# A change to a kernel

A Trainium2 kernel in Tile for eight cores. Each change is traced through the code before it is run; then its result is given, and at the end why.

## The inputs

From the reference program:

~~~python
kernel_name = 'mk_macaron_d1_jaxref_r8_7b8864'
_drawn_inputs = setup_float32
def setup_float32(seed: int=0):
    np.random.seed(seed)
    _w = jnp.asarray
    def _L0_attn_setup():
        import jax, jax.numpy as jnp
        import numpy as np
        B, S, E, H, G = (2, 256, 256, 16, 4)
        D = E // H
        key = jax.random.key(0)
        ks = jax.random.split(key, 7)
        scale = 1.0 / np.sqrt(E)
        x = jax.random.normal(ks[0], (B, S, E), dtype=jnp.float32)
        Wq = jax.random.normal(ks[1], (H, E, D), dtype=jnp.float32) * scale
        bq = jax.random.normal(ks[2], (H, D), dtype=jnp.float32) * 0.02
        Wk = jax.random.normal(ks[3], (G, E, D), dtype=jnp.float32) * scale
        bk = jax.random.normal(ks[4], (G, D), dtype=jnp.float32) * 0.02
        Wv = jax.random.normal(ks[5], (G, E, D), dtype=jnp.float32) * scale
        bv = jax.random.normal(ks[6], (G, D), dtype=jnp.float32) * 0.02
        return {'x': x, 'Wq': Wq, 'bq': bq, 'Wk': Wk, 'bk': bk, 'Wv': Wv, 'bv': bv}
    _L0_attn_in = _L0_attn_setup()
    def _L0_ffn_setup():
        import jax, jax.numpy as jnp
        import numpy as np
        H, I, E = (256, 512, 8)
        B, S = (2, 256)
        key = jax.random.key(0)
        ks = jax.random.split(key, 5)
        scale = 0.02
        return {'hidden_states': jax.random.normal(ks[0], (B, S, H), dtype=jnp.float32), 'router_w': jax.random.normal(ks[1], (H, E), dtype=jnp.float32) * scale, 'gate_w': jax.random.normal(ks[2], (E, H, I), dtype=jnp.float32) * scale, 'up_w': jax.random.normal(ks[3], (E, H, I), dtype=jnp.float32) * scale, 'down_w': jax.random.normal(ks[4], (E, I, H), dtype=jnp.float32) * scale}
    _L0_ffn_in = _L0_ffn_setup()
    _d = {'L0_attn_x': _L0_attn_in['x'], 'L0_attn_Wq': _L0_attn_in['Wq'], 'L0_attn_bq': _L0_attn_in['bq'], 'L0_attn_Wk': _L0_attn_in['Wk'], 'L0_attn_bk': _L0_attn_in['bk'], 'L0_attn_Wv': _L0_attn_in['Wv'], 'L0_attn_bv': _L0_attn_in['bv'], 'L0_ffn_router_w': _L0_ffn_in['router_w'], 'L0_ffn_gate_w': _L0_ffn_in['gate_w'], 'L0_ffn_up_w': _L0_ffn_in['up_w'], 'L0_ffn_down_w': _L0_ffn_in['down_w']}
    _x0 = _d['L0_attn_x']
    _d['L0_attn_x'] = jax.random.normal(jax.random.fold_in(jax.random.key(0), 1), (8, 256, 256), dtype=_x0.dtype)
    del _x0
    return _d
def setup_float32(seed=0):
    import zlib
    import numpy as np
    out = dict(_drawn_inputs(seed))
    spreads = {}
    factors = {'L0_attn_bq': 8.0,
     'L0_attn_bk': 8.0,
     'L0_ffn_router_w': 4.376,
     'L0_ffn_gate_w': 4.08,
     'L0_ffn_up_w': 4.045,
     'L0_ffn_down_w': 4.043}
    for name, (base, spread) in spreads.items():
        noise = np.random.default_rng([zlib.crc32(name.encode()), seed]).standard_normal(out[name].shape)
        drawn = base * np.exp(spread * noise) if base else spread * noise
        out[name] = jnp.asarray(drawn.astype(out[name].dtype))
    for name, factor in factors.items():
        out[name] = (out[name] * factor).astype(out[name].dtype)
    return out
def setup_inputs():
    return {k: jnp.asarray(v).astype(jnp.bfloat16) for k, v in setup_float32(0).items()}
~~~

## The kernel

This version passes the check below. Parts that the changes do not touch are left out, as marked.

~~~python
import concourse.bass as bass
from concourse import mybir
from concourse.libnrt import ArmIdentity, get_dma_mask_from_physical
from concourse.replica_groups import get_hbm_peer
F32 = mybir.dt.float32
F16 = mybir.dt.float16
BF = mybir.dt.bfloat16
U32 = mybir.dt.uint32
I32 = mybir.dt.int32
A = mybir.AluOpType
ACT = mybir.ActivationFunctionType
AX = mybir.AxisListType
E = mybir.EngineType
P = 128
CAP = 64
DEPTH = 4
NE = 8
def input_shard_spec():
    half = ("hbm", None, None)
    return {
        "L0_attn_x": (("core_a", "core_b", "hbm"), None, None),
        "L0_ffn_gate_w": half,
        "L0_ffn_up_w": half,
        "L0_ffn_down_w": half,
    }
def kernel(tc, ins, outs):
# ... lines 27 to 31 left out
    ) as pp:
        def pa(dt=F32, n=512, name="pa"):
            return pp.tile([P, n], dt, name=name, tag="pa", bufs=4)
        def pl(k, name="pl"):
            return pp.tile([P, 512], F32, name=name, tag=f"pl{k}", bufs=1)
        x0 = wp.tile([P, 2, 256], BF, name="x0")
        nc.sync.dma_start(out=x0[:], in_=x_d[0].rearrange("(t p) h -> p t h", p=P))
        rwb = wp.tile([P, 2, NE], BF, name="rwb")
        nc.scalar.dma_start(out=rwb[:], in_=ins["L0_ffn_router_w"].rearrange("(j p) e -> p j e", j=2))
        gate = [wp.tile([P, 4, 2, 512], BF, name=f"gate{k}") for k in range(2)]
        up = [wp.tile([P, 4, 2, 512], BF, name=f"up{k}") for k in range(2)]
        down = [wp.tile([P, 4, 4, 256], BF, name=f"down{k}") for k in range(2)]
        sync_dep = mybir.DependencyInfo(mybir.DependencyClass.Sync, mybir.DependencyReason.DATA)
        loads = []
        def load(out, in_):
            d = nc.sync.dma_start(out=out, in_=in_)
            if len(loads) >= DEPTH:
                tc.add_manual_dep(d.ins, loads[-DEPTH].ins.name, sync_dep, reason="pace")
            loads.append(d)
        for kind, i in ("g0", "u0", "g1", "u1", "g2", "u2", "d0", "d1", "g3", "u3", "d2", "d3"):
            i = int(i)
            if kind == "d":
                load(down[0][:, i], ins["L0_ffn_down_w"][i].rearrange("(c p) h -> p c h", p=P))
            else:
                w, src = (gate, "L0_ffn_gate_w") if kind == "g" else (up, "L0_ffn_up_w")
                load(w[0][:, i], ins[src][i].rearrange("(p j) i -> p j i", j=2))
        wqc = wp.tile([P, 16, 2, 16], BF, name="wqc")
        wkc = wp.tile([P, 4, 2, 16], BF, name="wkc")
        wv = wp.tile([P, 4, 2, 16], BF, name="wv")
# ... lines 61 to 63 left out
        bq4 = wp.tile([P, 4, 32], BF, name="bq4")
        bvr = wp.tile([P, 64], BF, name="bvr")
        onesf = wp.tile([P, P], F32, name="onesf")
        nc.vector.memset(onesf[:], 1.0)
        zer = wp.tile([P, 512], F16, name="zer")
        nc.vector.memset(zer[:], 0.0)
        mones = wp.tile([P, P], BF, name="mones")
        nc.vector.memset(mones[:], -1.0 / 256.0)
        ones16 = wp.tile([P, 256], F16, name="ones16")
        nc.vector.memset(ones16[:], 1.0)
        big16 = wp.tile([P, P], F16, name="big16")
        nc.gpsimd.memset(big16[:], 64.0)
        mhalf = wp.tile([P, 1], F32, name="mhalf")
        nc.gpsimd.memset(mhalf[:], -0.5)
        epst = wp.tile([P, 1], F32, name="epst")
        nc.vector.memset(epst[:], 1e-5)
        def diag(dt, name):
            t = wp.tile([P, P], dt, name=name)
            nc.gpsimd.affine_select(
                out=t[:], in_=onesf[:], pattern=[[-1, P]], compare_op=A.is_equal, fill=0.0, base=0, channel_multiplier=1
            )
            return t
        idb = diag(BF, "idb")
        tri = wp.tile([P, P], F16, name="tri")
# ... lines 88 to 90 left out
        iota8 = wp.tile([P, NE], F32, name="iota8")
# ... lines 92 to 94 left out
        off8 = wp.tile([P, NE], F16, name="off8")
# ... lines 96 to 98 left out
        iota_l = wp.tile([P, 12, CAP], F16, name="iota_l")
# ... lines 100 to 109 left out
        iota = wp.tile([P, NE, CAP], F16, name="iota")
# ... lines 111 to 113 left out
        far = wp.tile([P, 4, P], BF, name="far")
        nc.gpsimd.memset(far[:], 0.0)
        nc.gpsimd.affine_select(
            out=far[:], in_=far[:], pattern=[[0, 4], [1, P]], compare_op=A.is_ge, fill=-1e30, base=0,
            channel_multiplier=-1,
        )
        tsel = wp.tile([P, 4, P], F16, name="tsel")
# ... lines 121 to 128 left out
        wq = wp.tile([P, 2, 4, 4, 32], BF, name="wq")
        wk = wp.tile([P, 2, 4, 32], BF, name="wk")
        nc.gpsimd.memset(wq[:], 0.0)
        nc.gpsimd.memset(wk[:], 0.0)
        kbd = wp.tile([P, 4, 256], F16, name="kbd")
        nc.gpsimd.memset(kbd[:], 0.0)
        vau = wp.tile([P, 2, 4, 17], F16, name="vau")
        nc.gpsimd.memset(vau[:], 1.0)
        def pad_attention_weights():
            for j in range(2):
                nc.gpsimd.tensor_copy(
                    out=wq[:, j, :, :, 0:16], in_=wqc[:].rearrange("p (g t) j d -> p j t g d", t=4)[:, j]
                )
                nc.gpsimd.tensor_copy(out=wk[:, j, :, 0:16], in_=wkc[:, :, j])
        rwf = wp.tile([P, 2, NE], F32, name="rwf")
        rwh = wp.tile([P, 2, NE], BF, name="rwh")
        rwl = wp.tile([P, 2, NE], BF, name="rwl")
        def prepare_router(between):
            ncs_ps = pa(name="ncs_ps")
            for j in range(2):
                nc.tensor.matmul(ncs_ps[:, 0:NE], lhsT=mones[:], rhs=rwb[:, j], start=j == 0, stop=j == 1)
            nc.vector.tensor_tensor(
                out=rwf[:], in0=rwb[:], in1=ncs_ps[:, 0:NE].unsqueeze(1).to_broadcast([P, 2, NE]), op=A.add
            )
            between()
            nc.vector.tensor_copy(out=rwh[:], in_=rwf[:])
            nc.vector.tensor_tensor(out=rwl[:], in0=rwf[:], in1=rwh[:], op=A.subtract)
        class Norm:
            def __init__(self, tag=""):
                self.st = sp.tile([P, 2, 6], F32, name=tag + "st")
                self.mv = sp.tile([P, 2, 2], F32, name=tag + "mv")
                self.lnv = sp.tile([P, 2], F32, name=tag + "lnv")
                self.rstd = sp.tile([P, 2], F32, name=tag + "rstd")
                self.xn = sp.tile([P, 2, 256], F16, name=tag + "xn")
            def bn(self, x, t):
                nc.vector.bn_stats(out=self.st[:, t], in_=x[:, t])
            def aggr(self, t):
                nc.vector.bn_aggr(out=self.mv[:, t], in_=self.st[:, t])
            def stats(self, x, t):
                self.bn(x, t)
                self.aggr(t)
            def scale(self, lo, hi):
                nc.scalar.activation(out=self.lnv[:, lo:hi], in_=self.mv[:, lo:hi, 1], func=ACT.Ln, bias=epst[:])
                nc.scalar.activation(out=self.rstd[:, lo:hi], in_=self.lnv[:, lo:hi], func=ACT.Exp, scale=-0.5)
            def scale_pool(self, t):
                vpe = sp.tile([P, 1], F32, name="vpe")
                nc.gpsimd.tensor_scalar(
                    out=vpe[:], in0=self.mv[:, t, 1:2], scalar1=1e-5, scalar2=None, op0=A.add
                )
                nc.gpsimd.tensor_tensor(out=self.rstd[:, t : t + 1], in0=vpe[:], in1=mhalf[:], op=A.pow)
            def on_pool(self, x, t):
                nc.gpsimd.tensor_scalar(
                    out=self.xn[:, t], in0=x[:, t], scalar1=self.mv[:, t, 0:1], scalar2=self.rstd[:, t : t + 1],
                    op0=A.subtract, op1=A.mult,
                )
            def on_dve(self, x, t):
                nc.vector.tensor_scalar(
                    out=self.xn[:, t], in0=x[:, t], scalar1=self.mv[:, t, 0:1], scalar2=self.rstd[:, t : t + 1],
                    op0=A.subtract, op1=A.mult,
                )
        def warm(wm, n, cols=512):
            for _ in range(n):
                nc.tensor.matmul(wm[:, 0:cols], lhsT=zer[:, 0:P], rhs=zer[:, 0:cols], start=True, stop=True)
        class Route:
            def __init__(self, x, xdt, ident, rws, nrm, tag=""):
                self.x, self.xdt, self.ident, self.rws, self.nrm = x, xdt, ident, rws, nrm
                self.xT = sp.tile([P, 2, 2, P], xdt, name=tag + "xT")
                self.mx = sp.tile([P, 2], F32, name=tag + "mx")
                self.n = sp.tile([P, 2], F32, name=tag + "n")
                self.m8 = sp.tile([P, 2, 8], F32, name=tag + "m8")
                self.ix = sp.tile([P, 2, 8], U32, name=tag + "ix")
                self.oh = sp.tile([P, 2, NE], F16, name=tag + "oh")
                self.cj = sp.tile([P, 2, NE], F32, name=tag + "cj")
                self.code = sp.tile([P, 2], F32, name=tag + "code")
                self.disp = sp.tile([P, 2, NE * CAP], F16, name=tag + "disp")
                self.dT = sp.tile([P, 2, 4, P], F16, name=tag + "dT")
                self.lg, self.cd, self.xs_ps = {}, {}, {}
            def room(self, lo, hi, ps=None):
                n = hi - lo
                ps = ps or pa(name="rt_ps")
                self.lg[lo] = ps[:, 0 : n * NE].rearrange("p (t e) -> p t e", t=n)
                self.cd[lo] = ps[:, 256 : 256 + n * NE].rearrange("p (t e) -> p t e", t=n)
            def transpose(self, t, ps, on_act):
                v = ps[:].bitcast(self.xdt)[:, 0:256].rearrange("p (j n) -> p j n", j=2)
                for j in range(2):
                    nc.tensor.transpose(v[:, j], self.x[:, t, j * P : (j + 1) * P], self.ident[:])
                if on_act:
                    nc.scalar.copy(out=self.xT[:, t], in_=v)
                else:
                    nc.vector.tensor_copy(out=self.xT[:, t], in_=v)
            def transpose_half(self, t, j, ps, copy):
                v = ps[:].bitcast(self.xdt)[:, 0:P]
                nc.tensor.transpose(v, self.x[:, t, j * P : (j + 1) * P], self.ident[:])
                copy(out=self.xT[:, t, j], in_=v)
            def logits(self, lo, hi, halves=(0, 1)):
                terms = [(j, rw) for j in halves for rw in self.rws]
                for t in range(lo, hi):
                    for i, (j, rw) in enumerate(terms):
                        nc.tensor.matmul(
                            self.lg[lo][:, t - lo], lhsT=self.xT[:, t, j], rhs=rw[:, j], start=i == 0 and j == 0,
                            stop=i == len(terms) - 1 and j == 1,
                        )
            def pick(self, lo, hi):
                for _ in self.picking(lo, hi):
                    pass
            def picking(self, lo, hi):
                n = hi - lo
                nc.vector.tensor_reduce(out=self.mx[:, lo:hi], in_=self.lg[lo], axis=AX.X, op=A.max)
                yield
                nc.vector.tensor_tensor(
                    out=self.oh[:, lo:hi], in0=self.lg[lo], in1=self.mx[:, lo:hi].unsqueeze(2).to_broadcast([P, n, NE]),
                    op=A.is_equal,
                )
                yield
            def pick_first(self, lo, hi):
                for t in range(lo, hi):
                    nc.vector.max(out=self.m8[:, t], in_=self.lg[lo][:, t - lo])
                    nc.vector.max_index(out=self.ix[:, t], in_max=self.m8[:, t], in_values=self.lg[lo][:, t - lo])
                nc.vector.tensor_tensor(
                    out=self.oh[:, lo:hi], in0=iota8[:].unsqueeze(1).to_broadcast([P, hi - lo, NE]),
                    in1=self.ix[:, lo:hi, 0:1].to_broadcast([P, hi - lo, NE]), op=A.is_equal,
                )
                nc.vector.tensor_copy(out=self.mx[:, lo:hi], in_=self.m8[:, lo:hi, 0])
            def tied(self, out):
                nc.vector.tensor_reduce(out=self.n[:], in_=self.oh[:], axis=AX.X, op=A.add)
                nc.gpsimd.tensor_scalar(
                    out=out, in0=self.n[:], scalar1=1.0, scalar2=0.0, op0=A.is_equal, op1=A.is_equal
                )
            def rank(self, lo, hi):
                for t in range(lo, hi):
                    cd = self.cd[lo][:, t - lo]
                    nc.tensor.matmul(cd, lhsT=ones16[:, 0:P], rhs=off8[:], start=True, stop=False)
                    for u in range(t):
                        nc.tensor.matmul(cd, lhsT=ones16[:, 0:P], rhs=self.oh[:, u], start=False, stop=False)
                    nc.tensor.matmul(cd, lhsT=tri[:], rhs=self.oh[:, t], start=False, stop=True)
            def codes(self, lo, hi):
                for t in range(lo, hi):
                    nc.vector.tensor_tensor_reduce(
                        out=self.cj[:, t], in0=self.cd[lo][:, t - lo], in1=self.oh[:, t], scale=1.0, scalar=0.0, op0=A.mult,
                        op1=A.add, accum_out=self.code[:, t : t + 1],
                    )
            def dispatch(self, t, lo, hi):
                nc.vector.tensor_scalar(
                    out=self.disp[:, t, lo:hi], in0=iota[:].rearrange("p e c -> p (e c)")[:, lo:hi],
                    scalar1=self.code[:, t : t + 1], scalar2=None, op0=A.is_equal,
                )
            def slots(self, hf, dst, act):
                lo, hi = hf * 256, hf * 256 + 256
                for t in range(2):
                    self.slots_part(hf, t, lo, hi)
                self.slots_out(hf, 0, dst[:], act)
            def slots_part(self, b, t, lo, hi):
                if t == 0:
                    self.xs_ps[b] = [pl(2 * b + j, name=f"xs_ps{j}") for j in range(2)]
                for j in range(2):
                    nc.tensor.matmul(
                        self.xs_ps[b][j][:, 0 : hi - lo], lhsT=self.nrm.xn[:, t, bass.ds(j, P, step=2)],
                        rhs=self.disp[:, t, lo:hi], start=t == 0, stop=t == 1,
                    )
            def slots_out(self, b, at, dst, act):
                for j in range(2):
                    ps = self.xs_ps[b][j][:, at : at + dst.shape[-1]]
                    if j in act:
                        nc.scalar.copy(out=dst[:, j], in_=ps)
                    else:
                        nc.vector.tensor_copy(out=dst[:, j], in_=ps)
            def back(self, t, on_act, ps=None):
                ps = ps or pa(F16, 1024, name="dT_ps")
                v = ps[:, 0:512].rearrange("p (k n) -> p k n", k=4)
                for k in range(4):
                    nc.tensor.transpose(v[:, k], self.disp[:, t, k * P : (k + 1) * P], id16[:])
                if on_act:
                    nc.scalar.copy(out=self.dT[:, t], in_=v)
                else:
                    nc.vector.tensor_copy(out=self.dT[:, t], in_=v)
            def prob(self):
                mlg = sp.tile([P, 2], F32, name="mlg")
                nc.vector.tensor_tensor(out=mlg[:], in0=self.mx[:], in1=self.nrm.rstd[:], op=A.mult)
                th = sp.tile([P, 2], F32, name="th")
                nc.scalar.activation(out=th[:], in_=mlg[:], func=ACT.Tanh, scale=0.5)
                self.sc = sp.tile([P, 2], F32, name="sc")
                nc.vector.tensor_scalar(out=self.sc[:], in0=th[:], scalar1=1.0, scalar2=0.25, op0=A.add, op1=A.mult)
        def gate_up(i, src, col, ps=None, h=None):
            gu_ps = ps or pa(name="gu_ps")
            gu = gu_ps[:].rearrange("p (k m c) -> p k m c", k=2, m=4)
            for k, w in ((0, gate), (1, up)):
                for m in range(4):
                    for j in range(2):
# ... lines 317 to 320 left out
            sg = sp.tile([P, 4, CAP], F32, name="sg", bufs=3)
            nc.scalar.activation(out=sg[:], in_=gu[:, 0], func=ACT.Silu)
            h = h or sp.tile([P, 4, CAP], F16, name="h", bufs=8)
            nc.vector.tensor_tensor(out=h[:], in0=sg[:], in1=gu[:, 1], op=A.mult)
            return h
        def ffn_down(k, dst, on_act, pairs):
            y_ps = pl(k, name=f"y_ps{k}")
            for c in range(4):
                for r, i, h in pairs:
                    nc.tensor.matmul(
                        y_ps[CAP * r : CAP * (r + 1), 0:256], lhsT=h[:, c], rhs=down[i // 4][:, i % 4, c], start=c == 0,
                        stop=c == 3,
                    )
            if on_act:
                nc.scalar.copy(out=dst[:], in_=y_ps[:, 0:256])
            else:
                nc.vector.tensor_copy(out=dst[:], in_=y_ps[:, 0:256])
        def unpermute(rt, slots, first, last, o_ps=None, order=None):
            o_ps = o_ps or [pa(name="o_ps") for t in range(2)]
            for k, t in order or [(k, t) for k in slots for t in range(2)]:
                nc.tensor.matmul(
                    o_ps[t][:, 0:256], lhsT=rt.dT[:, t, k], rhs=slots[k][:], start=k == first, stop=k == last
                )
            return o_ps
        def combine(rt, o_ps, xo, t):
            nc.vector.scalar_tensor_tensor(
                out=xo[:, t], in0=o_ps[t][:, 0:256], scalar=rt.sc[:, t : t + 1], in1=rt.x[:, t], op0=A.mult, op1=A.add
            )
        def first_ffn(x, xo):
            wm = pa(name="wm")
            warm(wm, 4)
            nrm = Norm()
            rt = Route(x, BF, idb, (rwh, rwl), nrm)
# ... lines 354 to 360 left out
            nc.scalar.preload_act_table_set("silu_and_others")
            warm(wm, 2, 256)
            rt.logits(0, 2)
            warm(wm, 3, 256)
            rt.pick(0, 2)
            nrm.on_dve(x, 0)
            nrm.on_dve(x, 1)
            rt.rank(0, 2)
            warm(wm, 2)
            rt.codes(0, 2)
            xs = [sp.tile([P, 2, 256], F16, name=f"xs{hf}") for hf in range(2)]
            for t in range(2):
                rt.dispatch(t, 256, 512)
            rt.slots(1, xs[1], (0, 1))
            to_peer((xr[:], xs[1][:], cc.sems[0]))
            cc.wait_inc(cc.sems[0], 16, acquire=[xr[:]])
            for t in range(2):
                rt.dispatch(t, 0, 256)
            rt.slots(0, xs[0], (0,))
            ys = [sp.tile([P, 256], F16, name=f"ys{k}") for k in range(4)]
# ... lines 381 to 384 left out
            rt.back(1, False)
            g0 = gate_up(0, xr, 0)
            g1 = gate_up(1, xr, 1)
            g2 = gate_up(2, xr, 2)
            g3 = gate_up(3, xr, 3)
            ffn_down(2, ys[2], True, [(0, 0, g0), (1, 1, g1)])
            to_peer((yr[0][:], ys[2][:], cc.sems[1]))
            h3 = gate_up(3, xs[0], 3)
            ffn_down(3, ys[3], True, [(0, 2, g2), (1, 3, g3)])
            to_peer((yr[1][:], ys[3][:], cc.sems[2]))
            ffn_down(0, ys[0], True, [(0, 0, h0), (1, 1, h1)])
            rt.prob()
# ... lines 397 to 399 left out
            for i in range(2):
                cc.wait_inc(cc.sems[1 + i], 16, acquire=[yr[i][:]])
                unpermute(rt, {2 + i: yr[i]}, 0, 1, o_ps)
            unpermute(rt, {1: ys[1]}, 0, 1, o_ps)
            return rt, o_ps
        class Wide:
            def __init__(self):
                self.rz = [wp.tile([P, 16], F32, name=f"rz{t}") for t in range(2)]
                self.bad = wp.tile([P, 36], F16, name="bad")
                self.most = wp.tile([1, 3], I32, name="most")
            def sums(self, t):
                c = sp.tile([P, 16], F32, name="rzc")
                nc.gpsimd.tensor_scalar(
                    out=c[:], in0=self.rz[t][:], scalar1=1.0 / 60000.0, scalar2=512.0, op0=A.max, op1=A.min
                )
                d = sp.tile([P, 16], F32, name="rzd")
                nc.gpsimd.tensor_tensor(out=d[:], in0=c[:], in1=self.rz[t][:], op=A.subtract)
                nc.gpsimd.tensor_scalar(out=self.bad[:, t * 16 : (t + 1) * 16], in0=d[:], scalar1=0.0, scalar2=0.0, op0=A.is_equal, op1=A.is_equal)
            def count(self, ps, rt1, rt2):
                self.ps = ps
                for lo, rt in ((0, rt1), (NE + 36, rt2)):
                    for t in range(2):
                        nc.tensor.matmul(
                            ps[:, lo : lo + NE], lhsT=ones16[:, 0:P], rhs=rt.oh[:, t], start=t == 0, stop=t == 1
                        )
                nc.tensor.matmul(ps[:, NE : NE + 36], lhsT=big16[:], rhs=self.bad[:], start=True, stop=True)
            def reduce(self):
                ps, n = self.ps, NE + 36
                nc.vector.tensor_reduce(out=self.most[:, 1:2], in_=ps[0:1, 0:n], axis=AX.X, op=A.max)
                nc.vector.tensor_reduce(out=self.most[:, 2:3], in_=ps[0:1, n : n + NE], axis=AX.X, op=A.max)
                nc.vector.tensor_tensor(
                    out=self.most[:, 0:1], in0=self.most[:, 1:2], in1=self.most[:, 2:3], op=A.max
                )
            def load(self, k):
                return nc.values_load(self.most[0:1, k : k + 1], min_val=0, max_val=16384)
        def more_slots(rt, xo, rounds):
            with tc.For_i(0, rounds, 1):
                nc.vector.tensor_scalar(out=rt.code[:], in0=rt.code[:], scalar1=float(-CAP), scalar2=None, op0=A.add)
                xs = [sp.tile([P, 2, 256], F16, name=f"mxs{hf}") for hf in range(2)]
                ys = [sp.tile([P, 256], F16, name=f"mys{k}") for k in range(4)]
# ... lines 440 to 444 left out
                for k in range(4):
                    hs = []
                    for i in (2 * k, 2 * k + 1):
                        h = sp.tile([P, 4, CAP], F16, name=f"mh{i % 2}")
# ... lines 449 to 455 left out
        def wide_path(xs, xo):
            x = wp.tile([P, 2, 256], F32, name="wx")
            xnT = wp.tile([P, 2, 256], F16, name="wxnT")
            negm = wp.tile([P, P], F32, name="negm")
# ... lines 460 to 478 left out
            def ffn():
# ... lines 480 to 486 left out
                oh = sp.tile([P, 2, 12], F32, name="ohw")
# ... lines 488 to 493 left out
                w = sp.tile([P, 2, NE], F32, name="ww")
                for t in range(2):
                    nc.gpsimd.tensor_copy(out=w[:, t], in_=oh[:, t, bass.ds(nc.gpsimd.snap((pid_pool % 2) * 4), NE)])
                for hf in range(2):
                    with tc.For_i(0, 4, 1) as i:
                        h = sp.tile([P, 4, 256], F16, name="wh")
                        for m in range(0, 4, 2):
                            gu = [pl(k, name="wgu") for k in range(2)]
                            for k, ww in enumerate((gate[hf], up[hf])):
                                for n in range(2):
                                    for j in range(2):
# ... lines 505 to 509 left out
                            sg = sp.tile([P, 512], F32, name="wsg")
# ... lines 511 to 514 left out
                        for t in range(2):
                            y = pl(2 + t, name="wy")
                            for c in range(4):
                                nc.tensor.matmul(
                                    y[:, 0:256], lhsT=h[:, c, t * P : (t + 1) * P], rhs=down[hf][:, bass.ds(i, 1), c],
                                    start=c == 0, stop=c == 3,
                                )
# ... lines 522 to 525 left out
            def attention():
                norm()
                with tc.For_i(0, 4, 1) as g:
# ... lines 529 to 540 left out
                    kT = sp.tile([16, 256], F32, name="wkT")
                    nc.scalar.copy(out=kT[:], in_=kv[0:16, 0:256])
                    v = sp.tile([P, 2, 16], F16, name="wvv")
                    nc.scalar.copy(out=v[:], in_=kv[:, 256:288].rearrange("p (n d) -> p n d", n=2))
                    with tc.For_i(0, 4, 1) as t:
# ... lines 546 to 556 left out
                        qT = sp.tile([16, 256], F32, name="wqT")
                        nc.scalar.copy(out=qT[:], in_=q_ps[0:16, 0:256])
                        for n in range(2):
# ... lines 560 to 564 left out
                            s = sp.tile([P, 256], F32, name="wsc")
# ... lines 566 to 570 left out
                            nm = sp.tile([P, 2], F32, name="wnm")
# ... lines 572 to 575 left out
                            pr = sp.tile([P, 256], F16, name="wpr")
                            z = sp.tile([P, 2], F32, name="wz")
# ... lines 578 to 585 left out
                            pT = sp.tile([P, 256], F16, name="wpT")
# ... lines 587 to 599 left out
                with tc.If(layer == 0):
                    attention()
            nc.vector.tensor_copy(out=xo[:], in_=x[:])
        def middle(rt1, o_ps, x, xo, rt2):
            nrm, nrm2 = Norm(), rt2.nrm
            wm = pa(name="wm")
            q_ps = [[pl(2 * n + b, name=f"q_ps{2 * n + b}") for b in range(2)] for n in range(2)]
            qv = [[q[:, 0:256].rearrange("p (t n) -> p t n", t=2) for q in qs] for qs in q_ps]
            kv = []
            xnT = sp.tile([P, 2, 256], F16, name="xnT")
            qT = sp.tile([P, 2, 4, P], F16, name="qT")
            kT = sp.tile([P, 2, P], F16, name="kT")
            tv = {}
            def biases(n):
                for b in range(2):
                    nc.tensor.matmul(
                        qv[n][b], lhsT=bq4[:].rearrange("p g d -> p (g d)"), rhs=tsel[:, 2 * b : 2 * b + 2], start=True,
                        stop=False,
                    )
            def turn(t):
                tp = pa(F16, 1024, name="tp")
                tv[t] = tp[:, 0:256].rearrange("p (j n) -> p j n", j=2)
                for j in range(2):
                    nc.tensor.transpose(tv[t][:, j], nrm.xn[:, t, bass.ds(j, P, step=2)], id16[:])
            def turned(t, copy):
                copy(out=xnT[:, :, t * P : (t + 1) * P], in_=tv[t])
            def project_q(n):
                cols = slice(n * P, (n + 1) * P)
                for t in (0, 1, 2, 3) if n else (2, 3, 0, 1):
                    for j in range(2):
                        nc.tensor.matmul(
                            qv[n][t // 2][:, t % 2], lhsT=wq[:, j, t].rearrange("p g d -> p (g d)"), rhs=xnT[:, j, cols],
                            start=False, stop=t % 2 == 1 and j == 1,
                        )
            def project_k(n):
                cols = slice(n * P, (n + 1) * P)
                ps = pa(name="kv_ps")
                kv.append((ps[:, 0:P], q_ps[0][n][:, 256:320].rearrange("p (g d) -> p g d", g=4)))
                for j in range(2):
                    nc.tensor.matmul(
                        kv[n][0], lhsT=wk[:, j].rearrange("p g d -> p (g d)"), rhs=xnT[:, j, cols], start=j == 0, stop=j == 1
                    )
            def project_v(n):
                cols = slice(n * P, (n + 1) * P)
                nc.tensor.matmul(kv[n][1], lhsT=ones16[:, 0:P], rhs=bvr[:], start=True, stop=False)
                for j in range(2):
                    nc.tensor.matmul(kv[n][1], lhsT=xnT[:, j, cols], rhs=wv[:, :, j], start=False, stop=j == 1)
            def queries(n, copies):
                for b, copy in copies:
                    copy(out=qT[:, n, 2 * b : 2 * b + 2], in_=qv[n][b])
            def k_block(g, n):
                nc.vector.tensor_copy(
                    out=kbd[32 * g : 32 * g + 32, g, n * P : (n + 1) * P], in_=kT[32 * g : 32 * g + 32, n]
                )
            def key(n, g, copy):
                copy(out=kbd[32 * g : 32 * g + 32, g, n * P : (n + 1) * P], in_=kv[n][0][32 * g : 32 * g + 32])
            def keys(n):
                nc.vector.tensor_copy(out=kT[:, n], in_=kv[n][0])
            def values(n):
                nc.vector.tensor_copy(out=vau[:, n, :, 0:16], in_=kv[n][1])
            sps = {}
            def room(g, kt, qt):
                sps[g, kt, qt] = s = pa(name="s")
                nc.tensor.matmul(s[:], lhsT=idb[:], rhs=far[:].rearrange("p t n -> p (t n)"), start=True, stop=False)
            def score(g, kt, qt, mask=False, parts=1):
                if mask and (g, kt, qt) not in sps:
                    room(g, kt, qt)
                if not mask:
                    sps[g, kt, qt] = pa(name="s")
                for i in range(parts):
                    t = slice(i * 4 // parts, (i + 1) * 4 // parts)
                    nc.tensor.matmul(
                        sps[g, kt, qt][:].rearrange("p (t n) -> p t n", t=4)[:, t], lhsT=kbd[:, g, kt * P : (kt + 1) * P],
                        rhs=qT[:, qt, t], start=not mask, stop=True,
                    )
            def soften(g, kt, qt):
                p = sp.tile([P, 4, P], F16, name="p", bufs=6)
                nc.scalar.activation(
                    out=p[:].rearrange("p t n -> p (t n)"), in_=sps[g, kt, qt][:], func=ACT.Exp, scale=0.25
                )
                return p
            def causal(p):
                nc.gpsimd.affine_select(
                    out=p[:], in_=p[:], pattern=[[0, 4], [1, P]], compare_op=A.is_ge, fill=0.0, base=0,
                    channel_multiplier=-1,
                )
            rz = wide.rz
            tmp = [sp.tile([P, 16, 16], F32, name=f"tmp{t}") for t in range(2)]
            def finish(t, src, lo, hi):
                ov = src.rearrange("p (h d) -> p h d", d=17)
                c = slice(lo * 16, hi * 16)
                nc.vector.reciprocal(out=rz[t][:, lo:hi], in_=ov[:, :, 16])
                yield
                nc.vector.tensor_tensor(
                    out=tmp[t][:, lo:hi], in0=ov[:, :, 0:16], in1=rz[t][:, lo:hi].unsqueeze(2).to_broadcast([P, hi - lo, 16]),
                    op=A.mult,
                )
                yield
                nc.vector.tensor_tensor(
                    out=xo[:, t, c], in0=tmp[t][:, lo:hi].rearrange("p h d -> p (h d)"), in1=x[:, t, c], op=A.add
                )
                yield
            biases(0)
            biases(1)
            warm(wm, 4)
            combine(rt1, o_ps, x, 0)
            nrm.stats(x, 0)
            combine(rt1, o_ps, x, 1)
            nrm.scale(0, 1)
            nrm.on_dve(x, 0)
            nrm.bn(x, 1)
            turn(0)
            turned(0, nc.vector.tensor_copy)
            nrm.aggr(1)
            nrm.scale(1, 2)
            warm(wm, 1)
            project_k(0)
            project_q(0)
            key(0, 0, nc.vector.tensor_copy)
            key(0, 1, nc.scalar.copy)
            queries(0, ((1, nc.scalar.copy), (0, nc.vector.tensor_copy)))
            for g in (2, 3):
                key(0, g, nc.scalar.copy)
            nrm.on_dve(x, 1)
            room(2, 0, 0)
            score(0, 0, 0)
            turn(1)
            turned(1, nc.vector.tensor_copy)
            score(1, 0, 0)
            score(2, 0, 0, True)
            def attend0(g):
                for t in range(4):
                    nc.tensor.matmul(pvv[0][:, g, t], lhsT=p[g][:, t], rhs=vau[:, 0, g], start=True, stop=True)
            p = {g: soften(g, 0, 0) for g in range(3)}
            causal(p[0])
            causal(p[1])
            project_q(1)
            queries(1, ((0, nc.vector.tensor_copy), (1, nc.vector.tensor_copy)))
            project_v(0)
            score(3, 0, 0)
            p[3] = soften(3, 0, 0)
            project_k(1)
            key(1, 0, nc.vector.tensor_copy)
            keys(1)
            values(0)
            pv = [pl(2 + i, name=f"pv{i}") for i in range(2)]
            pvv = [t[:, 0:272].rearrange("p (g t d) -> p g t d", g=4, t=4) for t in pv]
            last = pv[0][:, 272:340]
            lastv = last.rearrange("p (t d) -> p t d", t=4)
            project_v(1)
            score(0, 0, 1, parts=2)
            pb = {0: soften(0, 0, 1)}
            for g in range(1, 4):
                k_block(g, 1)
            values(1)
            score(0, 1, 1)
            pc = {0: soften(0, 1, 1)}
            causal(p[3])
            score(1, 0, 1)
            attend0(0)
            score(1, 1, 1)
            attend0(1)
            attend0(2)
            attend0(3)
            causal(pc[0])
            for _ in finish(0, pv[0][:, 0:272], 0, 16):
                pass
            def attend1(g):
                dst = pv2v if g == 2 else pvv[1][:, g]
                for t in range(4):
                    nc.tensor.matmul(dst[:, t], lhsT=pb[g][:, t], rhs=vau[:, 0, g], start=True, stop=False)
                    nc.tensor.matmul(dst[:, t], lhsT=pc[g][:, t], rhs=vau[:, 1, g], start=False, stop=True)
            def attend_last(kt):
                for t in range(4):
                    nc.tensor.matmul(
                        lastv[:, t], lhsT=(pb, pc)[kt][3][:, t], rhs=vau[:, kt, 3], start=False, stop=kt == 1 and t == 3
                    )
            nrm2.bn(xo, 0)
            nrm2.aggr(0)
            for g in range(1, 4):
                pb[g] = soften(g, 0, 1)
                if g < 3:
                    score(g + 1, 0, 1)
                if g == 2:
                    room(3, 1, 1)
                    rt2.transpose(0, pl(0, name="xT_ps"), False)
                if g == 3:
                    fa, fc = finish(1, pv[1][:, 0:136], 0, 8), finish(1, last, 12, 16)
                    next(fa)
                    pv2 = pl(1, name="pv2")[:, 0:68]
                    pv2v = pv2.rearrange("p (t d) -> p t d", t=4)
                    attend1(2)
                    fb = finish(1, pv2, 8, 12)
                    nc.tensor.matmul(last, lhsT=zer[:, 0:P], rhs=zer[:, 0:68], start=True, stop=False)
                    attend_last(0)
                pc[g] = soften(g, 1, 1)
                if g == 1:
                    causal(pc[1])
                    nrm2.scale_pool(0)
                    nrm2.on_pool(xo, 0)
                    wide.sums(0)
                if g < 3:
                    score(g + 1, 1, 1, True)
                    attend1(g - 1)
            nc.scalar.preload_act_table_set("silu_and_others")
            wm = pa(name="wm")
            warm(wm, 1)
            attend_last(1)
            rt2.room(0, 1)
            rt2.logits(0, 1)
            pick = rt2.picking(0, 1)
            for step in (fb, fa, fb, fa, fc, fb, fc, fc, pick, pick):
                next(step)
            rt2.transpose_half(1, 0, pl(0, name="xT_ps"), nc.scalar.copy)
            warm(wm, 1)
            warm(wm, 1, 256)
            nrm2.bn(xo, 1)
            rt2.transpose_half(1, 1, pa(name="xT_ps"), nc.vector.tensor_copy)
            rt2.rank(0, 1)
            warm(wm, 1, 256)
        def second_ffn(rt1, rt):
            nrm, x = rt.nrm, rt.x
            xs = [sp.tile([P, 2, 256], F16, name=f"xs{hf}") for hf in range(2)]
            hh = []
            ys = [sp.tile([P, 256], F16, name=f"ys{k}") for k in range(4)]
            def dn(k):
                ffn_down(k, ys[k], k != 3, [(0, 2 * k, hh[2 * k]), (1, 2 * k + 1, hh[2 * k + 1])])
            rt.room(1, 2)
            nrm.aggr(1)
            nrm.scale_pool(1)
            wide.sums(1)
            rt.codes(0, 1)
            rt.dispatch(0, 0, 512)
            wm = pa(name="wm")
            rt.logits(1, 2, (0,))
            warm(wm, 1, 256)
            rt.logits(1, 2, (1,))
            warm(wm, 2, 256)
            rt.pick(1, 2)
            rt.back(0, True)
            warm(wm, 1, 256)
            rt.rank(1, 2)
            nrm.on_dve(x, 1)
            rt.codes(1, 2)
            rt.dispatch(1, 0, 128)
            rt.dispatch(1, 128, 512)
            rt.slots_part(0, 0, 0, 128)
            rt.slots_part(1, 0, 128, 512)
            warm(wm, 2, 256)
            rt.slots_part(0, 1, 0, 128)
            rt.slots_part(1, 1, 128, 512)
            rt.slots_out(0, 0, xs[0][:, :, 0:128], (0,))
            rt.slots_out(1, 0, xs[0][:, :, 128:256], (0,))
            rt.slots_out(1, 128, xs[1][:], (0,))
            rt1.tied(wide.bad[:, 32:34])
            rt.tied(wide.bad[:, 34:36])
            hh.append(gate_up(0, xs[0], 0))
            for i in range(1, NE):
                hh.append(gate_up(i, xs[i // 4], i % 4))
                if i == 2:
                    rt.back(1, True, pl(0, name="dT_ps")[:].bitcast(F16))
                    rt.prob()
                if i == 3:
                    wide.count(pl(1, name="cnt_ps"), rt1, rt)
                if i == 4:
                    wide.reduce()
            most = wide.load(0)
            dn(0)
            dn(1)
            dn(2)
            dn(3)
            order = [(0, 0), (1, 0), (2, 0), (0, 1), (3, 0), (1, 1), (2, 1), (3, 1)]
            return most, unpermute(rt, dict(enumerate(ys)), 0, 3, order=order)
        wide = Wide()
        x1 = wp.tile([P, 2, 256], F32, name="x1")
        x2 = wp.tile([P, 2, 256], F32, name="x2")
        x3 = wp.tile([P, 2, 256], BF, name="x3")
        xr = wp.tile([P, 2, 256], F16, name="xr")
        yr = [wp.tile([P, 256], F16, name=f"yr{i}") for i in range(2)]
        ev = [wp.tile([P, 8, 256], BF, name=f"ev{t}") for t in range(2)]
        root = {(a.node_id_4, a.logical): a.pa for a in (ArmIdentity(k, n=512) for k in range(512)) if a.logical % 8 == 0}
        with tc.collective(
            replica_groups=[list(range(8))], shared_outs=[t[:] for t in (xr, *yr, *ev, gate[1], up[1], down[1])], sems=8
        ) as cc:
            def to_peer(*moves):
                for arm in tc.SwitchCoreId([E.Pool], n=128):
                    peer = get_hbm_peer(arm.pa)
                    for dst, src, sem in moves:
                        cc.remote_dma(
                            dst, src, remote_sem=sem, pid=peer.peer_pid, routing_id=peer.peer_routing_id,
                            dma_engine_mask=peer.peer_dma_mask,
                        )
            with tc.manual_schedule(engines={E.PE, E.Activation, E.DVE, E.Pool}):
                nc.scalar.preload_act_table_set("natural_log_exp_and_others")
                rt1, o_ps = first_ffn(x0, x1)
                pad_attention_weights()
                to_peer(
                    *[
                        (w[1][:, i], w[0][:, i], cc.sems[3])
                        for i in range(4)
                        for w in (gate, up, down)
                    ]
                )
                cc.wait_inc(cc.sems[3], 192, acquire=[w[1][:] for w in (gate, up, down)])
                rt2 = Route(x2, F32, idf, (rwf,), Norm())
                middle(rt1, o_ps, x1, x2, rt2)
                most, o_ps = second_ffn(rt1, rt2)
                with tc.If(most > CAP):
                    more_slots(rt2, x2, (wide.load(2) - 1) // CAP)
                    with tc.If(wide.load(1) > CAP):
                        wide_path(x0, x2)
                        nc.vector.memset(rt2.sc[:], 0.0)
                        for t in range(2):
                            nc.vector.memset(o_ps[t][:, 0:256], 0.0)
                for t in range(2):
                    combine(rt2, o_ps, x3, t)
            for arm in tc.SwitchCoreId([E.Pool, E.SP], n=256):
                rank = arm.logical % 8
                to = root[arm.node_id_4, arm.logical - rank]
                mask = get_dma_mask_from_physical(arm.pa.phys, to.phys)
                if rank:
                    for t in range(2):
                        cc.remote_dma(
                            ev[t][:, rank], x3[:, t], remote_sem=cc.sems[4 + 2 * t + (rank > 3)], pid=to.pnc,
                            routing_id=to.rid, dma_engine_mask=mask,
                        )
                else:
                    for t in range(2):
                        nc.sync.dma_start(out=out_d[0, t * P : (t + 1) * P, :], in_=x3[:, t])
                    for t in range(2):
                        rows = slice(t * P, (t + 1) * P)
                        for far, r in ((0, slice(1, 4)), (1, slice(4, 8))):
                            cc.wait_inc(cc.sems[4 + 2 * t + far], 32 if far else 48, acquire=[ev[t][:, r]])
                            nc.sync.dma_start(out=out_d[r, rows, :].rearrange("r p h -> p r h"), in_=ev[t][:, r])
~~~

## The check

Each version is built for the chip and then run in the instruction-level simulator with its race detector on. The run must end, and the outputs must be finite and agree with the reference within bounds. A version can fail by a data race, a semaphore race, a deadlock, NaN or inf, wrong values, a read of memory that it has not written, or a refusal by the build. The simulator fills memory that was never written with NaN and refuses most reads of bytes that still belong to an earlier tile. Tile gives a tile its slot at its first write; tiles of one tag take their slots in the order in which the code first writes them, while other ready work may be reordered; a deadlock over slots is found when the kernel is built.

## Change 1, to the kernel above

~~~diff
--- before.py
+++ after.py
@@ -879,7 +879,7 @@
         ev = [wp.tile([P, 8, 256], BF, name=f"ev{t}") for t in range(2)]
         root = {(a.node_id_4, a.logical): a.pa for a in (ArmIdentity(k, n=512) for k in range(512)) if a.logical % 8 == 0}
         with tc.collective(
-            replica_groups=[list(range(8))], shared_outs=[t[:] for t in (xr, *yr, *ev, gate[1], up[1], down[1])], sems=8
+            replica_groups=[list(range(8))], shared_outs=[t[:] for t in (xr, *yr, *ev, gate[1], up[1], down[1])], sems=4
         ) as cc:
             def to_peer(*moves):
                 for arm in tc.SwitchCoreId([E.Pool], n=128):
@@ -920,7 +920,7 @@
                 if rank:
                     for t in range(2):
                         cc.remote_dma(
-                            ev[t][:, rank], x3[:, t], remote_sem=cc.sems[4 + 2 * t + (rank > 3)], pid=to.pnc,
+                            ev[t][:, rank], x3[:, t], remote_sem=cc.sems[2 * t + (rank > 3)], pid=to.pnc,
                             routing_id=to.rid, dma_engine_mask=mask,
                         )
                 else:
@@ -929,5 +929,5 @@
                     for t in range(2):
                         rows = slice(t * P, (t + 1) * P)
                         for far, r in ((0, slice(1, 4)), (1, slice(4, 8))):
-                            cc.wait_inc(cc.sems[4 + 2 * t + far], 32 if far else 48, acquire=[ev[t][:, r]])
+                            cc.wait_inc(cc.sems[2 * t + far], 32 if far else 48, acquire=[ev[t][:, r]])
                             nc.sync.dma_start(out=out_d[r, rows, :].rearrange("r p h -> p r h"), in_=ev[t][:, r])
~~~

### Trace

1. The diff has three hunks.
 - Hunk 1: `sems=8` becomes `sems=4`, so `cc.sems` holds indices 0 to 3.
 - Hunk 2: the senders of `x3[:, t]` into `ev[t][:, rank]` raise `cc.sems[2 * t + (rank > 3)]` instead of `cc.sems[4 + 2 * t + (rank > 3)]`.
 - Hunk 3: the root's waits before it stores `ev` use `cc.sems[2 * t + far]`.
 No buffer, bank, tag or shape changes.

2. Index range. For t=0 the index is 0 for ranks 1 to 3 and 1 for ranks 4 to 7. For t=1 it is 2 and 3. The maximum is 3, which `sems=4` covers. The other uses are `cc.sems[0]`, `cc.sems[1 + i]` with i in 0, 1, and `cc.sems[3]`. No index is out of range.

3. Are sender and waiter still paired? Rank 2, t=1 raises 2*1+0 = 2, and the root waits on 2 with `r = slice(1, 4)`. Rank 5, t=0 raises 1, and the root waits on 1 with `slice(4, 8)`. The formulas agree for every rank and t. The counts of 48 for three near ranks and 32 for four far ranks imply 16 and 8 per sender. The far sends carry a mask from `get_dma_mask_from_physical`, and both counts are unchanged from the passing version. The pairing holds.

4. Who else raises these four semaphores on the root, rank 0? Its HBM peer does, through `to_peer`:
 - sem 0: `to_peer((xr[:], xs[1][:], cc.sems[0]))`, waited by `cc.wait_inc(cc.sems[0], 16, acquire=[xr[:]])`.
 - sems 1 and 2: the `ys[2]` and `ys[3]` sends, waited by `cc.wait_inc(cc.sems[1 + i], 16, acquire=[yr[i][:]])`.
 - sem 3: twelve weight moves, 12*16 = 192, waited by `cc.wait_inc(cc.sems[3], 192, ...)`.
 Each semaphore on rank 0 now has two groups of increments: sem 0 gets 16 + 48, sem 1 gets 16 + 32, sem 2 gets 16 + 48, sem 3 gets 192 + 32. Before the change indices 4 to 7 kept the groups apart.

5. Can the second group arrive before the first wait on the root has been met? For the peer's own final send, that send follows its `combine` into `x3`, which follows its waits for data the root sent. Its own earlier sends to the root were also issued before. Issue does not prove completion, but this sender is at least tied to the root's progress.

6. The same question for a sender outside the root's pair. Such a core's `x3` depends on its own inputs and on `xr`, `yr` and the weights from its own peer. The pairs are set by `get_hbm_peer(arm.pa)`, two cores each, so of the seven senders six never receive any data from the root or from the root's peer. Nothing in the printed lines between `first_ffn` and the final `SwitchCoreId` makes those six wait until rank 0 has met its waits on sems 0 to 3: the only `cc.wait_inc` calls there are those on sems 0 to 3, all filled by the peer. Part of `first_ffn` is left out; the verdict does not rest on it.

7. By hand: a near core outside the root's pair (if the peer is rank 1, rank 2) runs ahead and finishes. Its t=0 send raises the root's sem 0 by 16. The root, running late, stands at the wait for 16 on sem 0 with no bytes of `xr` landed. The value 16 meets the wait, and `gate_up(0, xr, 0)` may read `xr` unfilled. Likewise two far cores at 8 each supply 16 on sem 1, where the root waits for `yr[0]`. On sem 3, the four far sends supply 32 of the 192. The Trainium skill's DMA page says that increments of two transfers in flight on one semaphore can fill a wait before the earlier data has landed.

8. Does anything close this? The engines and cores are unsynchronized except through semaphores, as the Trainium skill's architecture page states of the engines, and no barrier or root-to-sender signal appears before the final sends. Similar run times across cores would only make the early arrival unlikely, not ordered. A race detector judges the ordering, so the finding stands: one wait, two unordered sources.

9. The reverse direction: could the root's late wait be met by the early group? If `wait_inc` expects the total after the earlier wait, the final values 64, 48, 64 and 224 are right once all have arrived. No hang follows, since every increment is eventually delivered and each wait consumes its own count.

10. Remaining places: `x3`, `ev` and the output stores are unaltered, and no new operand or SBUF space appears.

11. Weighing: the mixing of unordered increments on the root's sems 0 to 3 exists on every schedule as missing order, while stale `xr` or `yr` data appears only on a skewed run. The forecast is a semaphore race, first reachable at the root's wait on `cc.sems[0]` or one of its three siblings.

Verdict before the run: it fails with a semaphore race (chance of passing: 7 in 100).

### Result

The version failed with a semaphore race.

~~~text
concourse.bass_interp.WorkerRaceCondition: Worker process crashed during simulation: 1 (exit code 1)
Worker 1 raised bass_rust.SemaphoreRace: core 1 (I-3684) increments semaphore 103:collective_2_88 from 16 to 32 and is ordered neither after PE's earlier waits for it nor after every update those waits counted: on hardware it may be what one of them saw instead.
~~~

## Trying a fix

Steps 4 to 8 found it: core 1 raises semaphore 103, `collective_2_88`, from 16 to 32, unordered after PE's waits and the updates they counted, as when a final send raises the slot of `xr` or `yr[1]`. The final sends need a slot of their own within four; each wait must count every increment.

~~~diff
--- before.py
+++ after.py
@@ -392,5 +392,5 @@
             h3 = gate_up(3, xs[0], 3)
             ffn_down(3, ys[3], True, [(0, 2, g2), (1, 3, g3)])
-            to_peer((yr[1][:], ys[3][:], cc.sems[2]))
+            to_peer((yr[1][:], ys[3][:], cc.sems[1]))
             ffn_down(0, ys[0], True, [(0, 0, h0), (1, 1, h1)])
             rt.prob()
@@ -398,6 +398,6 @@
             ffn_down(1, ys[1], False, [(0, 2, h2), (1, 3, h3)])
             o_ps = unpermute(rt, {0: ys[0]}, 0, 1)
+            cc.wait_inc(cc.sems[1], 32, acquire=[y[:] for y in yr])
             for i in range(2):
-                cc.wait_inc(cc.sems[1 + i], 16, acquire=[yr[i][:]])
                 unpermute(rt, {2 + i: yr[i]}, 0, 1, o_ps)
             unpermute(rt, {1: ys[1]}, 0, 1, o_ps)
@@ -921,5 +921,5 @@
                     for t in range(2):
                         cc.remote_dma(
-                            ev[t][:, rank], x3[:, t], remote_sem=cc.sems[2 * t + (rank > 3)], pid=to.pnc,
+                            ev[t][:, rank], x3[:, t], remote_sem=cc.sems[2], pid=to.pnc,
                             routing_id=to.rid, dma_engine_mask=mask,
                         )
@@ -927,7 +927,7 @@
                     for t in range(2):
                         nc.sync.dma_start(out=out_d[0, t * P : (t + 1) * P, :], in_=x3[:, t])
+                    cc.wait_inc(cc.sems[2], 160, acquire=[e[:, 1:8] for e in ev])
                     for t in range(2):
                         rows = slice(t * P, (t + 1) * P)
-                        for far, r in ((0, slice(1, 4)), (1, slice(4, 8))):
-                            cc.wait_inc(cc.sems[2 * t + far], 32 if far else 48, acquire=[ev[t][:, r]])
+                        for r in (slice(1, 4), slice(4, 8)):
                             nc.sync.dma_start(out=out_d[r, rows, :].rearrange("r p h -> p r h"), in_=ev[t][:, r])
~~~

Slot 0 carries only `xr`, slot 1 both `yr` moves with one wait for 32, slot 2 only the final sends, slot 3 only weights. The root waits for 2 * (48 + 32) = 160, so every increment is counted. The `yr` sends precede the joint wait, so no cycle arises. A wrong far-sender count or a fault in acquiring several buffers on one slot is the remaining risk, and it looks small. Chance of passing: 88 in 100.

The patched version passed the check.

The pass shows that four slots suffice when each wait counts all increments on its slot; it does not show that either merge was needed alone, and the patched version was not run on a chip. The try's "each wait must count every increment" is stricter than the rule: an increment that a wait does not count is also safe when it is ordered after that wait, or after the increments that the wait counted. A slot of their own for the final sends is thus one way to cure the fault, not the only one. The patch cures the fault and keeps `sems=4`. It gives up overlap: `unpermute` of `yr[0]` now waits for `yr[1]` too, and each store of `ev` waits for all seven senders and both values of t.

## Why change 1 failed

The deciding rule is the one that the message states: an increment that a wait did not count must be ordered after that wait, or after every update that the wait counted. Before the change, indices 4 to 7 protected these lines, since no final send raised a slot that guards `xr`, `yr` or the weights.

On a chip harm is possible: a core far enough ahead could supply the 16 while `xr` is still unfilled. The message says the increment "may be what one of them saw instead", and the Trainium skill's DMA page reports stale data when transfers in flight share a semaphore. That skew was not run.

The trace in hindsight. Steps 4, 6 and 7 decided it. The result confirms a missing order, for an increment by core 1; it does not say whether core 1 is one of the six senders outside the root's pair.

Step 9 is false in "each wait consumes its own count": a wait only compares, and the announced counts add up, to 16 + 48 = 64 on sem 0.

Step 8 goes too far in "no barrier or root-to-sender signal appears before the final sends". What holds for the six senders outside the root's pair is that no signal from the root to them follows its waits on sems 0 to 3, but the peer receives `xr`, `yr` and the weights from the root, each with a semaphore increment.

Step 5 left the peer open. On sem 0 its final send follows the root's wait, because the root's `ys[2]` needs `g0`, which reads `xr`, and the peer needs `yr[0]`. On sem 2 no printed line gives that order: the weight sends read only `w[0]`. If core 1 is the root's peer, sem 2 is therefore likely.

The patched version settles all of these senders alike: its final sends share no slot with an earlier transfer, and the one wait on their slot counts all 160.

To carry over. When a change lets a later group of remote sends reuse a semaphore slot, list every core that raises it and check that each later increment is ordered after the receiver's earlier waits, or after every increment that they counted. Matching indices and correct totals do not establish that order.
